# A change to a kernel

A Trainium2 kernel in Tile for eight cores. Each change is traced through the code before it is run; then its result is given, and at the end why.

## The inputs

From the reference program:

~~~python
kernel_name = 'mk_adj_ffn_d1_adj_r2_6ab273'
~~~

The reference program's inputs, by name, type and shape, before any split over the cores:

~~~text
x: bfloat16 [1354, 256]
adj: bfloat16 [1354, 1354]
L0_gnn_Wq: bfloat16 [256, 256]
L0_gnn_bq: bfloat16 [256]
L0_gnn_Wk: bfloat16 [256, 256]
L0_gnn_bk: bfloat16 [256]
L0_gnn_Wv: bfloat16 [256, 256]
L0_gnn_bv: bfloat16 [256]
L0_ffn_router_w: bfloat16 [256, 8]
L0_ffn_w1: bfloat16 [8, 256, 1024]
L0_ffn_b1: bfloat16 [8, 1024]
L0_ffn_w2: bfloat16 [8, 1024, 256]
L0_ffn_b2: bfloat16 [8, 256]
L0_ffn_gamma: bfloat16 [8, 256]
L0_ffn_beta: bfloat16 [8, 256]
~~~

## The kernel

This version passes the check below.

~~~python
import concourse.bass as bass
from concourse import mybir
from concourse.replica_groups import get_cc_xor_peer_info
AF = mybir.ActivationFunctionType
OP = mybir.AluOpType
AX = mybir.AxisListType
BF = mybir.dt.bfloat16
F32 = mybir.dt.float32
U32 = mybir.dt.uint32
ET = mybir.EngineType
N, D, F, E = 1354, 256, 1024, 8
NT = 11
TC = 170
HB = 85
C = 64
def input_shard_spec():
    return {}
def kernel(tc, ins, outs):
    nc = tc.nc
    with tc.sbuf_pool(name="sb", bufs=1) as sb, tc.psum_pool(name="ps", bufs=1) as ps:
        with tc.manual_schedule(engines={ET.PE, ET.DVE, ET.Activation, ET.Pool, ET.SP}):
            res, every = body(tc, nc, ins, sb, ps)
        gather(tc, nc, res, every, outs[0])
def gather(tc, nc, res, every, out):
    for h in range(2):
        nc.sync.dma_start(out=out[h * HB:(h + 1) * HB, :], in_=res[h][:])
    dup = 8 * TC - N
    with tc.collective(replica_groups=[list(range(8))], shared_outs=[t[:] for t in every], sems=2) as cc:
        for arm in tc.SwitchCoreId([ET.Pool], n=256):
            rank = arm.logical % 8
            if rank:
                to = get_cc_xor_peer_info(arm.logical, rank, node_id_4=arm.node_id_4)
                for h in range(2):
                    cc.remote_dma(every[h][:, rank - 1, :], res[h][:], remote_sem=cc.sems[h],
                                  pid=to.peer_pid, routing_id=to.peer_routing_id, dma_engine_mask=to.peer_dma_mask)
            else:
                inc = sum(get_cc_xor_peer_info(arm.logical + r, r, node_id_4=arm.node_id_4).peer_dma_mask.bit_count()
                          for r in range(1, 8))
                cc.wait_entry_barrier(synchronizes=[])
                for h in range(2):
                    cc.wait_inc(cc.sems[h], inc, acquire=[every[h][:]])
    rows = out[TC:7 * TC, :].rearrange("(r h p) d -> h p r d", h=2, p=HB)
    nc.sync.dma_start(out=rows[0], in_=every[0][:, :6, :])
    nc.scalar.dma_start(out=out[7 * TC:N - HB, :], in_=every[0][dup:, 6, :])
    nc.sync.dma_start(out=rows[1], in_=every[1][:, :6, :])
    nc.scalar.dma_start(out=out[N - HB:, :], in_=every[1][:, 6, :])
def body(tc, nc, ins, sb, ps):
    V, S, G, T = nc.vector, nc.scalar, nc.gpsimd, nc.tensor
    def st(shape, dt=F32, name=None, bufs=1):
        return sb.tile(shape, dt, name=name, tag=name, bufs=bufs)
    nbuf = {"A": 2, "B": 4, "C": 1, "D": 1}
    def pt(tag, dt=F32):
        w = 512 if dt == F32 else 1024
        return ps.tile([128, w], dt, name="ps_" + tag + ("f" if dt == F32 else "h"), tag=tag, bufs=nbuf[tag])
    x_sb = st([128, NT, D], BF, "x_sb")
    adj = st([HB, 2, N], BF, "adj")
    xo = st([HB + 1, 2, D], BF, "xo")
    wq = st([128, 2, D], BF, "wq")
    wk = st([128, 2, D], BF, "wk")
    wv = st([128, 2, D], BF, "wv")
    ones = st([128, 512], BF, "ones")
    V.memset(ones[:], 1.0)
    V.memset(x_sb[64:128, NT - 1, :], 0.0)
    idf = st([128, 128], F32, "idf")
    G.memset(idf[:], 0.0)
    G.affine_select(out=idf[:], in_=idf[:], compare_op=OP.not_equal, fill=1.0, base=0,
                    pattern=[[-1, 128]], channel_multiplier=1)
    def ldx(a, b, eng=nc.sync):
        eng.dma_start(out=x_sb[:, a:b, :], in_=ins["x"][a * 128:b * 128, :].rearrange("(t p) d -> p t d", p=128))
    pid = nc.sync.partition_id()
    start = nc.s_assert_within(pid * TC - (pid // 7) * (8 * TC - N), 0, N - TC,
                               skip_runtime_bounds_check_because="pid is in range(8)")
    ldx(0, 2, S)
    S.dma_start(out=wk[:], in_=ins["L0_gnn_Wk"].rearrange("(t p) d -> p t d", p=128))
    ldx(2, 5, S)
    S.preload_act_table_set("natural_log_exp_and_others")
    nc.sync.dma_start(out=xo[:HB], in_=ins["x"][bass.ds(start, TC), :].rearrange("(h p) d -> p h d", p=HB))
    nc.sync.dma_start(out=wq[:], in_=ins["L0_gnn_Wq"].rearrange("(t p) d -> p t d", p=128))
    ldx(5, 8)
    nc.sync.dma_start(out=adj[:], in_=ins["adj"][bass.ds(start, TC), :].rearrange("(h p) j -> p h j", p=HB))
    ldx(8, 10)
    nc.sync.dma_start(out=x_sb[:N - 1280, 10, :], in_=ins["x"][1280:N, :])
    rw = st([128, 2, E], BF, "rw")
    nc.sync.dma_start(out=rw[:], in_=ins["L0_ffn_router_w"].rearrange("(t p) e -> p t e", p=128))
    rows = st([64, 128], BF, "rows")
    nc.sync.dma_start(out=rows[:], in_=ins["L0_ffn_b1"].rearrange("e (t p) -> (e t) p", p=128))
    nc.sync.dma_start(out=wv[:], in_=ins["L0_gnn_Wv"].rearrange("(t p) d -> p t d", p=128))
    gam = st([E, D], BF, "gam")
    nc.sync.dma_start(out=gam[:], in_=ins["L0_ffn_gamma"][:, :])
    rows2 = st([16, 128], BF, "rows2")
    nc.sync.dma_start(out=rows2[:], in_=ins["L0_ffn_b2"].rearrange("e (t p) -> (e t) p", p=128))
    bet = st([E, D], BF, "bet")
    nc.sync.dma_start(out=bet[:], in_=ins["L0_ffn_beta"][:, :])
    w1, w2 = [], []
    for e in range(E):
        w1.append(st([128, 2, F], BF, f"w1_{e}"))
        w2.append(st([128, 8, D], BF, f"w2_{e}"))
        nc.sync.dma_start(out=w1[e][:], in_=ins["L0_ffn_w1"][e].rearrange("(t p) f -> p t f", p=128))
        nc.sync.dma_start(out=w2[e][:], in_=ins["L0_ffn_w2"][e].rearrange("(t p) d -> p t d", p=128))
    epa = st([128, 1], F32, "epa")
    V.memset(epa[:], 1e-5)
    epb = st([128, 1], F32, "epb")
    V.memset(epb[:], 1e-6)
    onf = st([128, 128], F32, "onf")
    G.memset(onf[:], 1.0)
    idb = st([128, 128], BF, "idb")
    V.tensor_copy(out=idb[:], in_=idf[:])
    id2 = st([HB, HB], BF, "id2")
    V.tensor_scalar(out=id2[:], in0=idf[:HB, :HB], scalar1=2.0, scalar2=None, op0=OP.mult)
    bqc = st([128, 2], BF, "bqc")
    G.dma_start(out=bqc[:], in_=ins["L0_gnn_bq"].rearrange("(t p) -> p t", p=128))
    bvc = st([128, 2], BF, "bvc")
    G.dma_start(out=bvc[:], in_=ins["L0_gnn_bv"].rearrange("(t p) -> p t", p=128))
    for h in range(2):
        G.dma_start(out=xo[HB:HB + 1, h, :], in_=ins["L0_gnn_bv"].rearrange("(o d) -> o d", o=1))
    iax = st([HB + 1, HB], BF, "iax")
    G.affine_select(out=iax[:], in_=idb[:HB + 1, :HB], compare_op=OP.is_ge, fill=1.0, base=HB - 1,
                    pattern=[[0, HB]], channel_multiplier=-1)
    eq = st([128, 4, 128], BF, "eq")
    G.affine_select(out=eq[:], in_=ones[:, :].rearrange("p (q r) -> p q r", q=4), compare_op=OP.is_ge, fill=0.0,
                    base=0, pattern=[[128, 4], [1, 128]], channel_multiplier=-C)
    G.affine_select(out=eq[:], in_=eq[:], compare_op=OP.is_ge, fill=0.0, base=C - 1,
                    pattern=[[-128, 4], [-1, 128]], channel_multiplier=C)
    tri = st([HB, HB], BF, "tri")
    G.affine_select(out=tri[:], in_=ones[:HB, :HB], compare_op=OP.is_ge, fill=0.0, base=0,
                    pattern=[[1, HB]], channel_multiplier=-1)
    ioe = st([HB, E], F32, "ioe")
    G.iota(ioe[:], pattern=[[1, E]], base=0, channel_multiplier=0, allow_small_or_imprecise_dtypes=True)
    iot = st([HB, C, E], BF, "iot")
    G.iota(iot[:], pattern=[[1, C], [0, E]], base=1, channel_multiplier=0, allow_small_or_imprecise_dtypes=True)
    wb = [pt("D")]
    def W(n, cols=512):
        for _ in range(n):
            T.matmul(out=wb[0][:, :cols], lhsT=ones[:, :128], rhs=ones[:, :cols], start=True, stop=True,
                     skip_group_check=True)
    def rstd(o, var, eps):
        S.activation(out=o, in_=var, func=AF.Ln, bias=eps)
        S.activation(out=o, in_=o, func=AF.Exp, scale=-0.5)
    class LN:
        def __init__(self, src, n, parts, name):
            self.src, self.n, self.parts = src, n, parts
            self.bs = st([parts, n, 6], F32, name + "_bs")
            self.mv = st([parts, n, 2], F32, name + "_mv")
            self.rs = st([parts, n], F32, name + "_rs")
            self.nm = st([parts, n], F32, name + "_nm")
        def stat(self, *idx):
            for i in idx:
                V.bn_stats(out=self.bs[:, i, :], in_=self.src[:, i, :])
        def aggr(self, *idx):
            for i in idx or range(self.n):
                V.bn_aggr(out=self.mv[:, i, :], in_=self.bs[:, i, :])
        def stats(self):
            self.stat(*range(self.n))
            self.aggr()
        def rstd(self):
            rstd(self.rs[:], self.mv[:, :, 1], 1e-5)
        def nmr(self):
            G.tensor_tensor(out=self.nm[:], in0=self.mv[:, :, 0], in1=self.rs[:], op=OP.mult)
            G.tensor_scalar(out=self.nm[:], in0=self.nm[:], scalar1=-1.0, scalar2=None, op0=OP.mult)
        def norm(self, eng, out, i):
            if eng == "A":
                S.activation(out=out, in_=self.src[:, i, :], func=AF.Identity, bias=self.nm[:, i:i + 1],
                             scale=self.rs[:, i:i + 1])
            else:
                (V if eng == "V" else G).tensor_scalar(out=out, in0=self.src[:, i, :], scalar1=self.mv[:, i, 0:1],
                                                       scalar2=self.rs[:, i:i + 1], op0=OP.subtract, op1=OP.mult)
    xnT = st([128, 2, N], BF, "xnT")
    lgs = [LN(x_sb[:, 0:4, :], 4, 128, "ln0"), LN(x_sb[:, 4:8, :], 4, 128, "ln1"), LN(x_sb[:, 8:11, :], 3, 128, "ln2")]
    lg0, lg1, lg2 = lgs
    lgo = LN(xo[:HB], 2, HB, "lno")
    xno = st([HB, 2, D], BF, "xno")
    xnoT = st([128, 2, TC], BF, "xnoT")
    dg = [st([128, 128], BF, f"dg{t}") for t in range(NT)]
    def rsj(t):
        return lgs[t // 4].rs[:, t % 4:t % 4 + 1]
    def diag(t, eng):
        if eng == "A":
            S.activation(out=dg[t][:], in_=idb[:], func=AF.Copy, scale=rsj(t))
        else:
            (V if eng == "V" else G).tensor_scalar(out=dg[t][:], in0=idb[:], scalar1=rsj(t), scalar2=None, op0=OP.mult)
    xn = st([128, NT, D], BF, "xn")
    def xnorm(eng, *ts):
        for t in ts:
            lgs[t // 4].norm(eng, xn[:, t, :], t % 4)
    def rows_of(t):
        return min(128, N - t * 128)
    def tr(a, n):
        p = pt("A")
        for i in range(n):
            m = rows_of(a + i)
            for dt in range(2):
                T.matmul(out=p[:, dt * 256 + i * 128:dt * 256 + i * 128 + m],
                         lhsT=x_sb[:m, a + i, dt * 128:(dt + 1) * 128], rhs=dg[a + i][:m, :m], start=True, stop=True)
        return p
    def ev(p, a, n, eng):
        m = min((a + n) * 128, N) - a * 128
        o = xnT[:, :, a * 128:a * 128 + m]
        i = p[:].rearrange("p (t j) -> p t j", t=2)[:, :, :m]
        V.tensor_copy(out=o, in_=i) if eng == "V" else S.copy(out=o, in_=i)
    def nmean(w, name):
        sm = st([128, 2], F32, name + "_s")
        jk = st([128, 2, D], BF, name + "_j")
        nm = st([128, 2], BF, name)
        for t in range(2):
            S.activation(out=jk[:, t, :], in_=w[:, t, :], func=AF.Copy, accum_out=sm[:, t:t + 1])
        S.mul(out=nm[:], in_=sm[:], mul=-1.0 / D)
        return nm
    W(8)
    nmk = nmean(wk, "nmk")
    s4 = st([128, 2], F32, "s4")
    j4 = st([128, 2, D], BF, "j4")
    S.activation(out=j4[:, 0, :], in_=x_sb[:, 4, :], func=AF.Copy, accum_out=s4[:, 0:1])
    S.activation(out=j4[:, 1, :], in_=x_sb[:, 4, :], func=AF.Square, accum_out=s4[:, 1:2])
    G.tensor_scalar(out=lg1.mv[:, 0, :], in0=s4[:], scalar1=1.0 / D, scalar2=None, op0=OP.mult)
    G.tensor_tensor(out=s4[:, 0:1], in0=lg1.mv[:, 0, 0:1], in1=lg1.mv[:, 0, 0:1], op=OP.mult)
    G.tensor_tensor(out=lg1.mv[:, 0, 1:2], in0=lg1.mv[:, 0, 1:2], in1=s4[:, 0:1], op=OP.subtract)
    lg0.stat(0, 1, 2)
    lgo.stats()
    lg0.stat(3)
    lg0.aggr()
    lgo.rstd()
    lg0.rstd()
    gm = st([128, 2, D], BF, "gm")
    pg = pt("C")
    for dt in range(2):
        for ot in range(2):
            l = wq[:, ot, dt * 128:(dt + 1) * 128]
            T.matmul(out=pg[:, dt * D:(dt + 1) * D], lhsT=l, rhs=wk[:, ot, :], start=(ot == 0), stop=False)
            T.matmul(out=pg[:, dt * D:(dt + 1) * D], lhsT=l, rhs=nmk[:, ot:ot + 1].to_broadcast([128, D]),
                     start=False, stop=(ot == 1))
    W(2)
    for h in range(2):
        lgo.norm("V", xno[:, h, :], h)
    S.mul(out=gm[:], in_=pg[:].rearrange("p (t d) -> p t d", t=2), mul=1.0 / 16)
    p = pt("B", BF)
    for h in range(2):
        for dt in range(2):
            T.transpose(out=p[:, dt * 256 + h * 86:dt * 256 + h * 86 + HB],
                        in_=xno[:, h, dt * 128:(dt + 1) * 128], identity=idb[:HB, :HB])
    diag(0, "V")
    diag(1, "V")
    diag(2, "A")
    diag(3, "A")
    p0 = tr(0, 2)
    for h in range(2):
        V.tensor_copy(out=xnoT[:, :, h * HB:(h + 1) * HB],
                      in_=p[:, :512].rearrange("p (t i) -> p t i", t=2)[:, :, h * 86:h * 86 + HB])
    ev(p0, 0, 2, "A")
    pk = pt("B")
    for dt in range(2):
        for ot in range(2):
            o = pk[:, dt:dt + 1]
            T.matmul(out=o, lhsT=wk[:, ot, dt * 128:(dt + 1) * 128], rhs=bqc[:, ot:ot + 1], start=(ot == 0), stop=False)
            T.matmul(out=o, lhsT=nmk[:, ot:ot + 1].to_broadcast([128, 128]), rhs=bqc[:, ot:ot + 1], start=False,
                     stop=(ot == 1))
    kb = st([128, 2], F32, "kb")
    V.tensor_scalar(out=kb[:], in0=pk[:, 0:2], scalar1=1.0 / 16, scalar2=None, op0=OP.mult)
    tT = st([128, 2, TC], BF, "tT")
    ptt = [pt("C"), pt("B")]
    for dt2 in range(2):
        for dt in range(2):
            T.matmul(out=ptt[dt2][:, :TC], lhsT=gm[:, dt, dt2 * 128:(dt2 + 1) * 128],
                     rhs=xnoT[:, dt, :], start=(dt == 0), stop=(dt == 1))
    p1 = tr(2, 2)
    for dt in range(2):
        S.activation(out=tT[:, dt, :], in_=ptt[dt][:, :TC], func=AF.Identity, bias=kb[:, dt:dt + 1])
    ev(p1, 2, 2, "A")
    pc = pt("D")
    for dt in range(2):
        T.matmul(out=pc[:, 0:E], lhsT=ones[:, :128], rhs=rw[:, dt, :], start=(dt == 0), stop=(dt == 1))
    T.matmul(out=pc[:, 8:72], lhsT=rows[:], rhs=idb[:64, :64], start=True, stop=True)
    pcs = st([128, 72], F32, "pcs")
    S.copy(out=pcs[:], in_=pc[:, :72])
    bcol = pcs[:, 8:72]
    rwc = st([128, 2, E], F32, "rwc")
    rwp = st([128, 2, 2, E], BF, "rwp")
    xnorm("G", 0, 1)
    G.tensor_scalar(out=pcs[:, 0:E], in0=pcs[:, 0:E], scalar1=-1.0 / D, scalar2=None, op0=OP.mult)
    G.tensor_tensor(out=rwc[:], in0=rw[:], in1=pcs[:, 0:E].unsqueeze(1).to_broadcast([128, 2, E]), op=OP.add)
    G.tensor_copy(out=rwp[:, :, 0, :], in_=rwc[:])
    G.tensor_tensor(out=rwp[:, :, 1, :], in0=rwc[:], in1=rwp[:, :, 0, :], op=OP.subtract)
    xnorm("G", 2, 3)
    lg1.stat(1, 2, 3)
    lg1.aggr(1, 2, 3)
    lg1.rstd()
    lg2.stats()
    diag(4, "A")
    diag(5, "A")
    diag(6, "V")
    diag(7, "V")
    xnorm("G", 4, 5, 6)
    groups = [(0, 512), (512, 1024), (1024, N)]
    sc = {}
    nr = st([HB, 3, 2], F32, "nr")
    n2 = st([HB, 2, 2], F32, "n2")
    P = st([HB, 2, NT * 128], BF, "P")
    G.memset(P[:, :, N:], 0.0)
    rsum = st([HB, 3, 2], F32, "rsum")
    def sadj(h, b, tag="B"):
        j0, j1 = groups[b]
        p = sc[h, b] = pt(tag)
        T.matmul(out=p[:HB, :j1 - j0], lhsT=id2[:], rhs=adj[:, h, j0:j1], start=True, stop=False)
    def scores(h, b):
        j0, j1 = groups[b]
        for dt in range(2):
            T.matmul(out=sc[h, b][:HB, :j1 - j0], lhsT=tT[:, dt, h * HB:(h + 1) * HB], rhs=xnT[:, dt, j0:j1],
                     start=False, stop=(dt == 1))
    def smax(h, b):
        j0, j1 = groups[b]
        V.tensor_reduce(out=(n2[:, 1, h:h + 1] if b == 2 else nr[:, b, h:h + 1]), in_=sc[h, b][:HB, :j1 - j0], axis=AX.X, op=OP.max, negate=True)
    def lmax(h):
        V.tensor_tensor(out=n2[:, 0, h:h + 1], in0=nr[:, 0, h:h + 1], in1=nr[:, 1, h:h + 1], op=OP.min)
    def expo(h, b):
        j0, j1 = groups[b]
        S.activation(out=P[:, h, j0:j1], in_=sc[h, b][:HB, :j1 - j0], func=AF.Exp, bias=n2[:, b // 2, h:h + 1],
                     accum_out=rsum[:, b, h:h + 1])
    sadj(0, 0)
    scores(0, 0)
    sadj(1, 0)
    pw = pt("C", BF)
    for dt in range(2):
        for h in range(2):
            T.transpose(out=pw[:, dt * 256 + h * 86:dt * 256 + h * 86 + HB],
                        in_=xo[:HB, h, dt * 128:(dt + 1) * 128], identity=idb[:HB, :HB])
    scores(1, 0)
    p2 = tr(4, 2)
    p3 = tr(6, 2)
    pvt = pt("D", BF)
    for dt in range(2):
        for ot in range(2):
            T.transpose(out=pvt[:, dt * D + ot * 128:dt * D + (ot + 1) * 128],
                        in_=wv[:, ot, dt * 128:(dt + 1) * 128], identity=idb[:])
    xoT = st([128, 2, 172], BF, "xoT")
    wcat = st([128, 2, D + 16], BF, "wcat")
    lg2.rstd()
    ev(p2, 4, 2, "A")
    smax(0, 0)
    ev(p3, 6, 2, "V")
    diag(8, "A")
    diag(9, "A")
    diag(10, "A")
    S.copy(out=xoT[:], in_=pw[:, :512].rearrange("p (t i) -> p t i", t=2)[:, :, :172])
    S.copy(out=wcat[:, :, :D], in_=pvt[:, :2 * D].rearrange("p (t d) -> p t d", t=2))
    smax(1, 0)
    sadj(0, 1)
    sadj(1, 1)
    scores(0, 1)
    p4 = tr(8, 2)
    scores(1, 1)
    p5 = tr(10, 1)
    ev(p4, 8, 2, "A")
    ev(p5, 10, 1, "A")
    smax(0, 1)
    lmax(0)
    smax(1, 1)
    lmax(1)
    expo(0, 0)
    expo(1, 0)
    expo(0, 1)
    expo(1, 1)
    sadj(0, 2, "D")
    sadj(1, 2, "C")
    scores(0, 2)
    scores(1, 2)
    smax(0, 2)
    smax(1, 2)
    nf = st([HB, 2], F32, "nf")
    dc = st([HB, 2, 2], F32, "dc")
    V.tensor_tensor(out=nf[:], in0=n2[:, 0, :], in1=n2[:, 1, :], op=OP.min)
    V.tensor_tensor(out=dc[:], in0=nf[:].unsqueeze(1).to_broadcast([HB, 2, 2]), in1=n2[:], op=OP.subtract)
    expo(0, 2)
    S.activation(out=dc[:], in_=dc[:], func=AF.Exp)
    expo(1, 2)
    PT = st([128, NT, TC], BF, "PT")
    tg = [range(0, 4), range(4, 8), range(8, NT)]
    pls = st([HB, 2 * E], F32, "pls")
    pxs = st([HB, 2, D], BF, "pxs")
    def ptr(b):
        p = pt("A", BF)
        for h in range(2):
            for i, t in enumerate(tg[b]):
                T.transpose(out=p[:, i * 172 + h * 86:i * 172 + h * 86 + HB], in_=P[:, h, t * 128:(t + 1) * 128],
                            identity=idb[:HB, :HB])
        return p
    def pev(b, p):
        n = len(tg[b])
        V.tensor_copy(out=PT[:, tg[b][0]:tg[b][0] + n, :].rearrange("p t (h i) -> p (t h) i", h=2),
                      in_=p[:, :n * 172].rearrange("p (t i) -> p t i", i=86)[:, :, :HB])
    def uacc(u, b, t0, t1):
        for dt in range(2):
            for t in tg[b]:
                T.matmul(out=u[dt][:, :TC], lhsT=xn[:, t, dt * 128:(dt + 1) * 128],
                         rhs=PT[:, t, :], start=(t == t0), stop=(t == t1))
    def uev(b, u):
        uT = st([128, 2, TC], BF, f"uT{b}")
        V.tensor_copy(out=uT[:, 0, :], in_=u[0][:, :TC])
        S.copy(out=uT[:, 1, :], in_=u[1][:, :TC])
        return uT
    def proj(uT, tag):
        px = [pt(tag), pt(tag)]
        for h in range(2):
            for dt in range(2):
                T.matmul(out=px[h][:HB, :D + 16], lhsT=uT[:, dt, h * HB:(h + 1) * HB], rhs=wcat[:, dt, :],
                         start=(dt == 0), stop=(dt == 1))
        return px
    q0 = ptr(0)
    pev(0, q0)
    xnorm("V", 7, 8, 9, 10)
    pv = pt("B")
    for dt in range(2):
        for ot in range(2):
            T.matmul(out=pv[:, dt * 16:(dt + 1) * 16], lhsT=wv[:, ot, dt * 128:(dt + 1) * 128],
                     rhs=rwp[:, ot].rearrange("p k e -> p (k e)"), start=(ot == 0), stop=(ot == 1))
    for h in range(2):
        for dt in range(2):
            o = pv[:HB, 256 + h * 16:256 + (h + 1) * 16]
            r = rwp[:, dt].rearrange("p k e -> p (k e)")
            T.matmul(out=o, lhsT=bvc[:, dt:dt + 1].to_broadcast([128, HB]), rhs=r, start=(dt == 0), stop=False)
            T.matmul(out=o, lhsT=xoT[:, dt, h * 86:h * 86 + HB], rhs=r, start=False, stop=(dt == 1))
    ua = [pt("B"), pt("B")]
    wb[0] = ua[1]
    W(1)
    uacc(ua, 0, 0, 7)
    q1 = ptr(1)
    pev(1, q1)
    q2 = ptr(2)
    pev(2, q2)
    acc = pt("D")
    for h in range(2):
        T.matmul(out=acc[:HB, h * D:(h + 1) * D], lhsT=iax[:], rhs=xo[:, h, :], start=(h == 0), stop=False,
                 skip_group_check=True)
    pls = st([HB, 2, 2, E], F32, "pls")
    pvl = st([128, 2, E], F32, "pvl")
    pvw = pv[:, :32].rearrange("p (t k e) -> p t k e", t=2, k=2)
    V.tensor_copy(out=pvl[:], in_=pvw[:, :, 1])
    V.tensor_copy(out=pls[:], in_=pv[:HB, 256:288].rearrange("p (h k e) -> p h k e", h=2, k=2))
    V.tensor_tensor(out=pvl[:], in0=pvw[:, :, 0], in1=pvl[:], op=OP.add)
    V.tensor_copy(out=wcat[:, :, D:D + E], in_=pvl[:])
    rsi = st([HB, 2], F32, "rsi")
    sg = st([HB, 2, 2], F32, "sg")
    G.tensor_tensor(out=rsum[:, 0, :], in0=rsum[:, 0, :], in1=rsum[:, 1, :], op=OP.add)
    G.tensor_tensor(out=sg[:], in0=rsum[:, 0:3:2, :], in1=dc[:], op=OP.mult)
    G.tensor_tensor(out=rsi[:], in0=sg[:, 0, :], in1=sg[:, 1, :], op=OP.add)
    uacc(ua, 1, 0, 7)
    V.tensor_tensor(out=wcat[:, :, D + E:], in0=pvl[:], in1=wcat[:, :, D:D + E], op=OP.subtract)
    V.reciprocal(out=rsi[:], in_=rsi[:])
    G.tensor_tensor(out=sg[:], in0=dc[:], in1=rsi[:].unsqueeze(1).to_broadcast([HB, 2, 2]), op=OP.mult)
    ub = [pt("C"), pt("B")]
    uacc(ub, 2, 8, 10)
    uTa = uev(0, ua)
    px1 = proj(uTa, "A")
    uTb = uev(1, ub)
    px2 = proj(uTb, "B")
    at = st([HB, 2, 2, D], BF, "at")
    pl = st([HB, 2, E], F32, "pl")
    for g, px in enumerate((px1, px2)):
        for h in range(2):
            S.activation(out=at[:, g, h, :], in_=px[h][:HB, :D], func=AF.Copy, scale=sg[:, g, h:h + 1])
            T.matmul(out=acc[:HB, h * D:(h + 1) * D], lhsT=idb[:HB, :HB], rhs=at[:, g, h, :], start=False,
                     stop=(g == 1 and h == 1), skip_group_check=True)
            w = pls[:, h].rearrange("p k e -> p (k e)")
            V.scalar_tensor_tensor(out=w, in0=px[h][:HB, D:D + 16], scalar=sg[:, g, h:h + 1], in1=w,
                                   op0=OP.mult, op1=OP.add)
    V.tensor_tensor(out=pl[:], in0=pls[:, :, 0], in1=pls[:, :, 1], op=OP.add)
    x1 = acc[:HB, :].rearrange("p (h d) -> p h d", h=2)
    lx = LN(x1, 2, HB, "lx")
    v8 = st([HB, 2, 8], F32, "v8")
    i8 = st([HB, 2, 8], U32, "i8")
    for h in range(2):
        V.max(out=v8[:, h, :], in_=pl[:, h, :])
    for h in range(2):
        V.max_index(out=i8[:, h, :], in_max=v8[:, h, :], in_values=pl[:, h, :])
    mk = st([HB, 2, 2, E], BF, "mk")
    V.tensor_tensor(out=mk[:], in0=ioe[:].unsqueeze(1).unsqueeze(1).to_broadcast([HB, 2, 2, E]),
                    in1=i8[:, :, 0:2].rearrange("p h k -> p k h").unsqueeze(3).to_broadcast([HB, 2, 2, E]),
                    op=OP.is_equal)
    ms = st([HB, 2, E], BF, "ms")
    V.tensor_tensor(out=ms[:], in0=mk[:, 0], in1=mk[:, 1], op=OP.add)
    lx.stats()
    lx.rstd()
    pp = pt("A")
    T.matmul(out=pp[:HB, 0:E], lhsT=tri[:], rhs=ms[:, 0, :], start=True, stop=True)
    T.matmul(out=pp[:HB, E:2 * E], lhsT=tri[:], rhs=ms[:, 1, :], start=True, stop=False)
    T.matmul(out=pp[:HB, E:2 * E], lhsT=ones[:HB, :HB], rhs=ms[:, 0, :], start=False, stop=True)
    gamb = st([128, 4, D], BF, "gamb")
    for q2 in range(2):
        p = pt("B")
        for k in range(2):
            T.matmul(out=p[:, k * D:(k + 1) * D], lhsT=eq[:E, 2 * q2 + k, :], rhs=gam[:], start=True, stop=True)
        S.copy(out=gamb[:, 2 * q2:2 * q2 + 2, :], in_=p[:].rearrange("p (t d) -> p t d", t=2))
    p2c = pt("C")
    T.matmul(out=p2c[:, :16], lhsT=rows2[:], rhs=idb[:16, :16], start=True, stop=True)
    b2c = st([128, 16], F32, "b2c")
    S.copy(out=b2c[:], in_=p2c[:, :16])
    wb[0] = pt("A")
    W(6)
    pm = st([HB, 2, E], BF, "pm")
    V.tensor_tensor(out=pm[:], in0=pp[:HB, :2 * E].rearrange("p (h e) -> p h e", h=2), in1=ms[:], op=OP.mult)
    sel = st([HB, 2, C, E], BF, "sel")
    def mksel(h):
        V.tensor_tensor(out=sel[:, h], in0=iot[:], in1=pm[:, h, :].unsqueeze(1).to_broadcast([HB, C, E]),
                        op=OP.is_equal)
    mksel(0)
    V.scalar_tensor_tensor(out=lx.nm[:], in0=lx.mv[:, :, 0], scalar=-1.0, in1=lx.rs[:], op0=OP.mult, op1=OP.mult)
    xf = st([HB, 2, D], BF, "xf")
    lx.norm("A", xf[:, 0, :], 0)
    mksel(1)
    lx.norm("A", xf[:, 1, :], 1)
    dl = st([HB, 2], F32, "dl")
    g2 = st([HB, 2, 2], F32, "g2")
    ex = st([HB, 2], F32, "ex")
    G.tensor_tensor(out=dl[:], in0=v8[:, :, 1], in1=v8[:, :, 0], op=OP.subtract)
    G.tensor_tensor(out=dl[:], in0=dl[:], in1=lx.rs[:], op=OP.mult)
    S.activation(out=ex[:], in_=dl[:], func=AF.Exp)
    G.tensor_scalar(out=dl[:], in0=ex[:], scalar1=1.0, scalar2=None, op0=OP.add)
    V.reciprocal(out=g2[:, 0, :], in_=dl[:])
    G.tensor_tensor(out=g2[:, 1, :], in0=ex[:], in1=g2[:, 0, :], op=OP.mult)
    wm = st([HB, 2, 2, E], F32, "wm")
    G.tensor_tensor(out=wm[:], in0=mk[:], in1=g2[:].unsqueeze(3).to_broadcast([HB, 2, 2, E]), op=OP.mult)
    wt = st([HB, 2, E], BF, "wt")
    G.tensor_tensor(out=wt[:], in0=wm[:, 0], in1=wm[:, 1], op=OP.add)
    xs = st([128, 2, E, C], BF, "xs")
    xsb = st([128, 2, E, C], BF, "xsb")
    for e0 in (0, 4):
        for dt in range(2):
            p = pt("B")
            for h in range(2):
                T.matmul(out=p[:, :4 * C], lhsT=xf[:, h, dt * 128:(dt + 1) * 128], rhs=sel[:, h, :, e0:e0 + 4],
                         start=(h == 0), stop=(h == 1))
            i = p[:, :4 * C].rearrange("p (c e) -> p e c", e=4)
            V.tensor_copy(out=xs[:, dt, e0:e0 + 4], in_=i) if dt == 0 else S.copy(out=xs[:, dt, e0:e0 + 4], in_=i)
    b2v = b2c[:].rearrange("p (e t) -> p t e", t=2)
    ws = st([HB, 2, E, C], BF, "ws")
    for e0 in (0, 4):
        G.tensor_tensor(out=xsb[:, :, e0:e0 + 4], in0=xs[:, :, e0:e0 + 4],
                        in1=b2v[:, :, e0:e0 + 4].unsqueeze(3).to_broadcast([128, 2, 4, C]), op=OP.add)
        if e0 == 0:
            for h in range(2):
                G.tensor_tensor(out=ws[:, h], in0=sel[:, h].rearrange("p c e -> p e c"),
                                in1=wt[:, h, :].unsqueeze(2).to_broadcast([HB, E, C]), op=OP.mult)
    every = [st([HB, 7, D], BF, f"every{h}") for h in range(2)]
    for t in every:
        G.memset(t[:], 0.0)
    hTs, pzs, zts = {}, {}, {}
    def Hst(e):
        hT = hTs[e] = st([128, 8, C], BF, "hT", bufs=3)
        pa, pb = pt("B"), pt("B")
        for ft in (3, 4, 5, 6, 7, 0, 1, 2):
            p, o = (pa, ft - 3) if ft >= 3 else (pb, ft)
            for dt in range(2):
                T.matmul(out=p[:, o * C:(o + 1) * C], lhsT=w1[e][:, dt, ft * 128:(ft + 1) * 128],
                         rhs=xs[:, dt, e, :], start=(o == 0 and dt == 0), stop=(ft in (2, 7) and dt == 1))
        for ft in range(3, 8):
            S.activation(out=hT[:, ft, :], in_=pa[:, (ft - 3) * C:(ft - 2) * C], func=AF.Relu,
                         bias=bcol[:, e * 8 + ft:e * 8 + ft + 1])
        for ft in range(3):
            V.tensor_scalar(out=hT[:, ft, :], in0=pb[:, ft * C:(ft + 1) * C], scalar1=bcol[:, e * 8 + ft:e * 8 + ft + 1],
                            scalar2=0.0, op0=OP.add, op1=OP.max)
    def Zst(e):
        q, e2 = divmod(e, 2)
        if e2 == 0:
            pzs[q] = pt("A")
        pz, hT = pzs[q], hTs[e]
        for ft in range(8):
            for dt in range(2):
                o = dt * 128 + e2 * C
                T.matmul(out=pz[:, o:o + C], lhsT=w2[e][:, ft, dt * 128:(dt + 1) * 128], rhs=hT[:, ft, :],
                         start=(e2 == 0 and ft == 0 and dt == 0), stop=(e2 == 1 and dt == 1 and ft == 7))
        if e2 == 1:
            zT = zts[q] = st([128, 2, 2, C], BF, "zT", bufs=2)
            V.tensor_tensor(out=zT[:], in0=pz[:, :256].rearrange("p (t e c) -> p t e c", t=2, e=2),
                            in1=xsb[:, :, e - 1:e + 1, :], op=OP.add)
    zgs = {}
    def Tst(q):
        z = pt("C" if q % 2 == 0 else "B")
        zT = zts[q]
        for dt in range(2):
            T.matmul(out=z[:, dt * 128:(dt + 1) * 128], lhsT=zT[:, dt].rearrange("p e c -> p (e c)"), rhs=idb[:],
                     start=True, stop=True)
        for h in range(2):
            T.matmul(out=z[:, 256 + h * HB:256 + (h + 1) * HB],
                     lhsT=ws[:, h, 2 * q:2 * q + 2, :].rearrange("p e c -> p (e c)"), rhs=idb[:HB, :HB],
                     start=True, stop=True)
        bs = st([128, 6], F32, "zbs", bufs=2)
        mv = st([128, 2], F32, "zmv", bufs=2)
        V.bn_stats(out=bs[:], in_=z[:, :D])
        V.bn_aggr(out=mv[:], in_=bs[:])
        zgs[q] = z, mv
    def Rst(q):
        z, mv = zgs[q]
        rs = st([128, 1], F32, "zrs", bufs=2)
        rstd(rs[:], mv[:, 1:2], 1e-6)
        zg = st([128, D], BF, "zg", bufs=2)
        V.scalar_tensor_tensor(out=zg[:], in0=z[:, :D], scalar=mv[:, 0:1], in1=gamb[:, q, :],
                               op0=OP.subtract, op1=OP.mult)
        wsT = st([128, TC], BF, "wsT", bufs=2)
        S.activation(out=wsT[:], in_=z[:, 256:256 + TC], func=AF.Copy, scale=rs[:])
        zgs[q] = zg, wsT
    def ACC(q):
        zg, wsT = zgs[q]
        for h in range(2):
            T.matmul(out=acc[:HB, h * D:(h + 1) * D], lhsT=wsT[:, h * HB:(h + 1) * HB], rhs=zg[:],
                     start=False, stop=(q == 3), skip_group_check=True)
    Hst(0)
    Hst(1)
    Zst(0)
    Hst(2)
    Zst(1)
    p = pt("C")
    for h in range(2):
        T.matmul(out=p[:E, h * HB:(h + 1) * HB], lhsT=wt[:, h, :], rhs=idb[:HB, :HB], start=True, stop=True)
    wtT = st([E, TC], BF, "wtT")
    S.copy(out=wtT[:], in_=p[:E, :TC])
    for h in range(2):
        T.matmul(out=acc[:HB, h * D:(h + 1) * D], lhsT=wtT[:, h * HB:(h + 1) * HB], rhs=bet[:],
                 start=False, stop=False, skip_group_check=True)
    Hst(3)
    Zst(2)
    Tst(0)
    Hst(4)
    Rst(0)
    Zst(3)
    Hst(5)
    Zst(4)
    ACC(0)
    Tst(1)
    Hst(6)
    Rst(1)
    Zst(5)
    Hst(7)
    Zst(6)
    ACC(1)
    Tst(2)
    Zst(7)
    Rst(2)
    Tst(3)
    Rst(3)
    ACC(2)
    ACC(3)
    res = [st([HB, D], BF, f"res{h}") for h in range(2)]
    V.tensor_copy(out=res[0][:], in_=acc[:HB, :D])
    S.copy(out=res[1][:], in_=acc[:HB, D:])
    return res, every
~~~

## The check

Each version is built for the chip and then run in the instruction-level simulator with its race detector on. The run must end, and the outputs must be finite and agree with the reference within bounds. A version can fail by a data race, a semaphore race, a deadlock, NaN or inf, wrong values, a read of memory that it has not written, or a refusal by the build. The simulator fills memory that was never written with NaN and refuses most reads of bytes that still belong to an earlier tile. Tile gives a tile its slot at its first write; tiles of one tag take their slots in the order in which the code first writes them, while other ready work may be reordered; a deadlock over slots is found when the kernel is built.

## Change 1, to the kernel above

~~~diff
--- before.py
+++ after.py
@@ -453,14 +453,23 @@
     px2 = proj(uTb, "B")
     at = st([HB, 2, 2, D], BF, "at")
     pl = st([HB, 2, E], F32, "pl")
-    for g, px in enumerate((px1, px2)):
-        for h in range(2):
-            S.activation(out=at[:, g, h, :], in_=px[h][:HB, :D], func=AF.Copy, scale=sg[:, g, h:h + 1])
-            T.matmul(out=acc[:HB, h * D:(h + 1) * D], lhsT=idb[:HB, :HB], rhs=at[:, g, h, :], start=False,
-                     stop=(g == 1 and h == 1), skip_group_check=True)
-            w = pls[:, h].rearrange("p k e -> p (k e)")
-            V.scalar_tensor_tensor(out=w, in0=px[h][:HB, D:D + 16], scalar=sg[:, g, h:h + 1], in1=w,
-                                   op0=OP.mult, op1=OP.add)
+    px = (px1, px2)
+    def xat(g, h):
+        S.activation(out=at[:, g, h, :], in_=px[g][h][:HB, :D], func=AF.Copy, scale=sg[:, g, h:h + 1])
+        T.matmul(out=acc[:HB, h * D:(h + 1) * D], lhsT=idb[:HB, :HB], rhs=at[:, g, h, :], start=False,
+                 stop=(g == 1 and h == 1), skip_group_check=True)
+    def xlog(g, h):
+        w = pls[:, h].rearrange("p k e -> p (k e)")
+        V.scalar_tensor_tensor(out=w, in0=px[g][h][:HB, D:D + 16], scalar=sg[:, g, h:h + 1], in1=w,
+                               op0=OP.mult, op1=OP.add)
+    xat(0, 0)
+    xlog(0, 1)
+    xat(0, 1)
+    xlog(0, 0)
+    xlog(1, 0)
+    xat(1, 0)
+    xlog(1, 1)
+    xat(1, 1)
     V.tensor_tensor(out=pl[:], in0=pls[:, :, 0], in1=pls[:, :, 1], op=OP.add)
     x1 = acc[:HB, :].rearrange("p (h d) -> p h d", h=2)
     lx = LN(x1, 2, HB, "lx")
@@ -477,11 +486,6 @@
     ms = st([HB, 2, E], BF, "ms")
     V.tensor_tensor(out=ms[:], in0=mk[:, 0], in1=mk[:, 1], op=OP.add)
     lx.stats()
-    lx.rstd()
-    pp = pt("A")
-    T.matmul(out=pp[:HB, 0:E], lhsT=tri[:], rhs=ms[:, 0, :], start=True, stop=True)
-    T.matmul(out=pp[:HB, E:2 * E], lhsT=tri[:], rhs=ms[:, 1, :], start=True, stop=False)
-    T.matmul(out=pp[:HB, E:2 * E], lhsT=ones[:HB, :HB], rhs=ms[:, 0, :], start=False, stop=True)
     gamb = st([128, 4, D], BF, "gamb")
     for q2 in range(2):
         p = pt("B")
@@ -492,6 +496,11 @@
     T.matmul(out=p2c[:, :16], lhsT=rows2[:], rhs=idb[:16, :16], start=True, stop=True)
     b2c = st([128, 16], F32, "b2c")
     S.copy(out=b2c[:], in_=p2c[:, :16])
+    pp = pt("A")
+    T.matmul(out=pp[:HB, 0:E], lhsT=tri[:], rhs=ms[:, 0, :], start=True, stop=True)
+    T.matmul(out=pp[:HB, E:2 * E], lhsT=tri[:], rhs=ms[:, 1, :], start=True, stop=False)
+    T.matmul(out=pp[:HB, E:2 * E], lhsT=ones[:HB, :HB], rhs=ms[:, 0, :], start=False, stop=True)
+    lx.rstd()
     wb[0] = pt("A")
     W(6)
     pm = st([HB, 2, E], BF, "pm")
@@ -522,13 +531,14 @@
     xs = st([128, 2, E, C], BF, "xs")
     xsb = st([128, 2, E, C], BF, "xsb")
     for e0 in (0, 4):
-        for dt in range(2):
-            p = pt("B")
-            for h in range(2):
-                T.matmul(out=p[:, :4 * C], lhsT=xf[:, h, dt * 128:(dt + 1) * 128], rhs=sel[:, h, :, e0:e0 + 4],
+        p = [pt("B"), pt("B")]
+        for h in range(2):
+            for dt in range(2):
+                T.matmul(out=p[dt][:, :4 * C], lhsT=xf[:, h, dt * 128:(dt + 1) * 128], rhs=sel[:, h, :, e0:e0 + 4],
                          start=(h == 0), stop=(h == 1))
-            i = p[:, :4 * C].rearrange("p (c e) -> p e c", e=4)
-            V.tensor_copy(out=xs[:, dt, e0:e0 + 4], in_=i) if dt == 0 else S.copy(out=xs[:, dt, e0:e0 + 4], in_=i)
+        i = [q[:, :4 * C].rearrange("p (c e) -> p e c", e=4) for q in p]
+        V.tensor_copy(out=xs[:, 0, e0:e0 + 4], in_=i[0])
+        S.copy(out=xs[:, 1, e0:e0 + 4], in_=i[1])
     b2v = b2c[:].rearrange("p (e t) -> p t e", t=2)
     ws = st([HB, 2, E, C], BF, "ws")
     for e0 in (0, 4):
@@ -571,15 +581,20 @@
             V.tensor_tensor(out=zT[:], in0=pz[:, :256].rearrange("p (t e c) -> p t e c", t=2, e=2),
                             in1=xsb[:, :, e - 1:e + 1, :], op=OP.add)
     zgs = {}
+    wps = {}
+    def Wst(q):
+        p = wps[q] = pt("B" if q == 2 else "C")
+        for h in range(2):
+            T.matmul(out=p[:, 256 + h * HB:256 + (h + 1) * HB],
+                     lhsT=ws[:, h, 2 * q:2 * q + 2, :].rearrange("p e c -> p (e c)"), rhs=idb[:HB, :HB],
+                     start=True, stop=True)
     def Tst(q):
-        z = pt("C" if q % 2 == 0 else "B")
+        if q < 3:
+            Wst(q)
+        z = wps[q] if q < 3 else pt("B")
         zT = zts[q]
         for dt in range(2):
             T.matmul(out=z[:, dt * 128:(dt + 1) * 128], lhsT=zT[:, dt].rearrange("p e c -> p (e c)"), rhs=idb[:],
-                     start=True, stop=True)
-        for h in range(2):
-            T.matmul(out=z[:, 256 + h * HB:256 + (h + 1) * HB],
-                     lhsT=ws[:, h, 2 * q:2 * q + 2, :].rearrange("p e c -> p (e c)"), rhs=idb[:HB, :HB],
                      start=True, stop=True)
         bs = st([128, 6], F32, "zbs", bufs=2)
         mv = st([128, 2], F32, "zmv", bufs=2)
@@ -594,45 +609,46 @@
         V.scalar_tensor_tensor(out=zg[:], in0=z[:, :D], scalar=mv[:, 0:1], in1=gamb[:, q, :],
                                op0=OP.subtract, op1=OP.mult)
         wsT = st([128, TC], BF, "wsT", bufs=2)
-        S.activation(out=wsT[:], in_=z[:, 256:256 + TC], func=AF.Copy, scale=rs[:])
+        S.activation(out=wsT[:], in_=wps[q][:, 256:256 + TC], func=AF.Copy, scale=rs[:])
         zgs[q] = zg, wsT
     def ACC(q):
         zg, wsT = zgs[q]
         for h in range(2):
             T.matmul(out=acc[:HB, h * D:(h + 1) * D], lhsT=wsT[:, h * HB:(h + 1) * HB], rhs=zg[:],
                      start=False, stop=(q == 3), skip_group_check=True)
+    wtT = st([E, TC], BF, "wtT")
     Hst(0)
     Hst(1)
     Zst(0)
     Hst(2)
+    p = pt("C")
+    for h in range(2):
+        T.matmul(out=p[:E, h * HB:(h + 1) * HB], lhsT=wt[:, h, :], rhs=idb[:HB, :HB], start=True, stop=True)
+    S.copy(out=wtT[:], in_=p[:E, :TC])
     Zst(1)
-    p = pt("C")
-    for h in range(2):
-        T.matmul(out=p[:E, h * HB:(h + 1) * HB], lhsT=wt[:, h, :], rhs=idb[:HB, :HB], start=True, stop=True)
-    wtT = st([E, TC], BF, "wtT")
-    S.copy(out=wtT[:], in_=p[:E, :TC])
-    for h in range(2):
-        T.matmul(out=acc[:HB, h * D:(h + 1) * D], lhsT=wtT[:, h * HB:(h + 1) * HB], rhs=bet[:],
-                 start=False, stop=False, skip_group_check=True)
     Hst(3)
     Zst(2)
     Tst(0)
     Hst(4)
     Rst(0)
+    for h in range(2):
+        T.matmul(out=acc[:HB, h * D:(h + 1) * D], lhsT=wtT[:, h * HB:(h + 1) * HB], rhs=bet[:],
+                 start=False, stop=False, skip_group_check=True)
     Zst(3)
     Hst(5)
     Zst(4)
-    ACC(0)
     Tst(1)
     Hst(6)
     Rst(1)
+    ACC(0)
     Zst(5)
     Hst(7)
+    Wst(3)
     Zst(6)
+    Tst(2)
+    Rst(2)
     ACC(1)
-    Tst(2)
     Zst(7)
-    Rst(2)
     Tst(3)
     Rst(3)
     ACC(2)
~~~

### Trace

1. The diff, hunk by hunk.
 - Projection tail: the `g`/`h` loop becomes `xat` (ACT scale, PE add into `acc`, tag D) and `xlog` (DVE update of `pls`), called in a new order on `px1` (tag A) and `px2` (tag B).
 - `pp` (tag A) and `lx.rstd()` move below the `gamb` tiles (B) and `p2c` (C).
 - The gather into `xs` holds two B tiles at once, with `h` outermost.
 - `Wst(q)` is split out of `Tst`: its tile has tag B for q=2, else C. `Tst(3)` takes a separate B tile.
 - `Rst` reads `wps[q]`.
 - `wtT` transposes earlier; the `bet` matmuls, `ACC(0)`, `ACC(1)`, `Tst(2)`, `Rst(2)` and `Wst(3)` move.

2. Does the new `xat`/`xlog` order lose an update? DVE now runs (0,1), (0,0), (1,0), (1,1). For h=0 the order is g=0 then g=1; for h=1 likewise. `w` names `pls[:, h]`, disjoint per h, and `pls` is filled by `V.tensor_copy(out=pls[:], ...)` earlier on the same engine. `pl` is formed after all four. PE still adds (0,0), (0,1), (1,0), (1,1), so `stop` stays on the last one. No sum is lost.

3. Can ACT and DVE meet in one bank there? `px1[0]` is read by ACT first, then DVE; `px1[1]` by DVE first, then ACT. The Trainium skill's PSUM page says that even two reads of one bank and quadrant by different engines collide. Both accesses are of the same Tile tensor, and Tile serializes same-bank pairs of two engines within a tensor. Its edges follow the traced order: xat(0,0) before xlog(0,0), xlog(0,1) before xat(0,1). All edges point forward in that order, so they form no cycle.

4. Names: `px` is bound once in `body`; `proj` has its own local. In `i = [q[:, :4 * C]... for q in p]` the `q` is local to the comprehension. The closures get the intended objects.

5. The moved `pp`. Does it read or hold anything out of order? `ms` is written before by DVE; `tri` and `ones` are old. Tag A has two slots, last held by `px1[0]` and `px1[1]`, whose readers are `xat(0,*)` and `xlog(0,*)`, all earlier. `pp` takes one and `wb[0]` the other. `pm` reads `pp` afterwards, before `Zst(0)` needs a slot. `gamb` takes B tiles: those earlier in line (`pv`, `ua`, `ub[1]`, `px2`) have all their readers above. `p2c` takes C after `ub[0]`, read by `uev(1, ub)`. The slots come free.

6. The moved `lx.rstd()`: ACT now copies `gamb` twice and `b2c`, then runs Ln and Exp into `lx.rs`. The first users are `lx.nm` on DVE, `lx.norm` on ACT and `dl` on Pool, all below. The ACT copies wait on PE matmuls of `gam`, `eq` and `rows2`, which wait on nothing from `lx.rs`. The value exists before its use.

7. Gather: e0=0 opens `p[0]` and `p[1]`, two banks of tag B. Order of matmuls: h=0 into both, h=1 into both. Could a `start` clear the other's partial sum? The PSUM page of the Trainium skill limits the clearing to the bank that holds the output, and two live tiles have two banks. The `p[dt]` group is start at h=0, stop at h=1. N is 64·4 = 256 columns. `i[0]` goes to `xs[:, 0]`, `i[1]` to `xs[:, 1]`, as before. With e0=4 two further B tiles are used; the older ones are the `gamb` and `px2` tiles, already read. Accumulation is intact.

8. Tag C, one slot, in order of first write: `p2c`; the `wtT` transpose; `Wst(0)`; `Wst(1)`; `Wst(3)`. Last readers: `S.copy(out=b2c...)`; `S.copy(out=wtT...)` above `Zst(1)`; `Rst(0)`; `Rst(1)`; `Rst(3)`. `Wst(0)` sits in `Tst(0)`, after the `wtT` copy. `Wst(1)` sits in `Tst(1)`, after `Rst(0)`. `Wst(3)` follows `Hst(7)`, after `Rst(1)`. Does anything ask for C while `Wst(3)` holds it? `Tst(2)` takes B and `Tst(3)` takes B. No waiter depends on a later instruction.

9. Tag B, four slots: each `Hst` uses two and its ACT and DVE readers are inside it. `Tst(2)` follows `Hst(7)` with `Rst(2)` right after; `Tst(3)` takes one, with `Rst(3)` right after. At most three or so are unread at any point. Tag A: `Zst(4)` needs the `Zst(0)`/`Zst(1)` tile, read at `Zst(1)`; `Zst(6)` needs that read at `Zst(3)`.

10. SBUF rings of two. `zT`: q=2 is written in `Zst(5)`, after `Tst(0)`; q=3 in `Zst(7)`, after `Tst(1)`. `zmv`: `Tst(2)` needs `Rst(0)`, `Tst(3)` needs `Rst(1)`; both are above. `zg` and `wsT`: `Rst(2)` needs q=0 released, and `ACC(0)` now stands before `Zst(5)`, above `Rst(2)`. `Rst(3)` needs q=1, and `ACC(1)` stands before `Zst(7)`. `hT`, three slots: `Hst(3)` needs `Zst(0)`, `Hst(7)` needs `Zst(4)`; both precede. No ring stalls.

11. Does writing the `ws` half before the `zT` half break data? `Wst` writes columns 256 to 425 with `start=True, stop=True`; then `Tst` writes 0 to 255, also single matmuls with `start`. The clearing touches bits, not data, as the PSUM page states, and nothing accumulates afterwards in that bank. `Rst` reads `z[:, :D]` and `wps[q][:, 256:256 + TC]`; for q=3 these are two tiles, each written: 128 stationary columns fill all partitions. `ws` is complete on Pool (all E at once) before any `Wst`, tracked as a dependency. `wps[q]` is set for q = 0, 1, 2 in `Tst` and for 3 by the explicit call.

12. `acc`: the `bet` matmuls come after `Rst(0)`, with `wtT` copied long before, and `start=False`. The bits of both halves were set by the `iax` matmuls and no other tile uses D afterwards. `ACC(0..3)` each occur once, `stop` on q=3. The `lx` readers of `acc` precede these writes in traced order, so Tile makes PE wait. The sum has the same terms.

13. Weighing: no new engine, dtype or SBUF tile appears. The riskiest new access is `Wst(3)`, holding the single C slot across `Tst(2)`; `pt("B" if q == 2 else "C")` with `Rst(1)` placed earlier closes it. Next is `Rst(2)` ahead of `ACC(1)`, closed by `ACC(0)` above it. The forecast is a pass.

Verdict before the run: it passes the check (chance of passing: 91 in 100).

### Result

The version passed the check.

## Why change 1 passed

A near version deadlocked:

~~~text
concourse.bass_interp.DeadlockException: Deadlock detected!
Tile ps_Cf_1053 (needed by I-1054, InstMatmult from kernel.py::588) is waiting for a slot of tag 'C' of pool 'ps' (bufs=1); all of that tag's slots are held by ps_Cf_1033.
If the tiles on a line above must be live at the same time, raise bufs= for their tag or give some of them another tag.
Core 0, ins I-1055, InstMatmult from kernel.py::588 deadlocked waiting for instruction I-1054, InstMatmult from kernel.py::588 to start in instruction I-1055
Core 0, ins I-1057, InstMatmult from kernel.py::597 deadlocked waiting for instruction I-1055, InstMatmult from kernel.py::588 to start in instruction I-1057
[cut]
~~~

From that version to this one:

~~~diff
--- before.py
+++ after.py
@@ -584,5 +584,5 @@
     wps = {}
     def Wst(q):
-        p = wps[q] = pt("C")
+        p = wps[q] = pt("B" if q == 2 else "C")
         for h in range(2):
             T.matmul(out=p[:, 256 + h * HB:256 + (h + 1) * HB],
@@ -592,5 +592,5 @@
         if q < 3:
             Wst(q)
-        z = wps[q] if q < 2 else pt("B")
+        z = wps[q] if q < 3 else pt("B")
         zT = zts[q]
         for dt in range(2):
~~~

Tag `"C"` has one slot, and `Wst(3)` takes it after `Hst(7)`. Its tile is read only in `Rst(3)`, by `in_=wps[q][:, 256:256 + TC]`. Between those two come `Tst(2)`, whose `Wst(2)` opens a tile, and `Rst(2)`. A q=2 tile on `"C"` would wait for `Rst(3)`, while `Rst(3)` stands behind `Rst(2)` on the scalar queue and reads what `Tst(3)` writes; `Rst(2)` reads the tile of that waiting matmul, and `Tst(3)` comes after it on the tensor queue. `pt("B" if q == 2 else "C")` sends q=2 to the four-slot tag, so `"C"` passes in order from `Wst(1)`, freed by `Rst(1)`, to `Wst(3)`.

The near version had `pt("C")` for every q. Its message says `ps_Cf_1053`, needed by I-1054 at `kernel.py::588`, waits for a `'C'` slot held by `ps_Cf_1033`. Counted from the hunk header, 588 is the `T.matmul` inside `Wst`. The message does not give q, but the lines that differ change only q=2 and the deadlock went with them, so the waiting tile is `Wst(2)`'s; the `"C"` tile written just before it is `Wst(3)`'s, the holder. I-1055, also at 588, waits for I-1054, and I-1057 at 597 waits for I-1055.

The rule comes from the message and the code's `"C": 1`: a one-slot tag cannot hold two tiles when the first is released only behind the second's use. The near version deadlocked, so its program gave no result. The passing version's run shows nothing about the chip.

The trace in hindsight. Step 8 decided it. It listed the `"C"` tiles in first-write order (`p2c`, the `wtT` transpose, `Wst(0)`, `Wst(1)`, `Wst(3)`), and its question about who asks for `"C"` while `Wst(3)` holds it is the near version's fault. Step 13 named that access and the line that closes it. Step 9's "three or so" is a loose bound: in the printed order two `"B"` tiles at most are unread at a time from `Hst(0)` on. The pass settles the slot doubts of steps 5 and 8 to 10 for this build, and in the simulator the accumulation doubts of steps 7, 11 and 12. The bank-sharing doubt of step 3 is settled for the simulator's detector only; the chip was not run.

To carry over. When a tile of a one-slot tag is moved ahead of an older stage, list that tag's tiles in first-write order and check that each one's last reader comes, on its queue, before anything that needs the next tile.
